# A change to a kernel

A Trainium2 kernel in raw Bass for eight cores. Each change is traced through the code before it is run; then its result is given, and at the end why.

## The inputs

The reference program's inputs, by name, type and shape, before any split over the cores:

~~~text
x: float32 [64, 64, 64, 32]
L0_conv_w1r: float32 [32, 32, 16, 16, 16]
L0_conv_w1i: float32 [32, 32, 16, 16, 16]
L0_conv_w2r: float32 [32, 32, 16, 16, 16]
L0_conv_w2i: float32 [32, 32, 16, 16, 16]
L0_conv_w3r: float32 [32, 32, 16, 16, 16]
L0_conv_w3i: float32 [32, 32, 16, 16, 16]
L0_conv_w4r: float32 [32, 32, 16, 16, 16]
L0_conv_w4i: float32 [32, 32, 16, 16, 16]
L1_conv_grid: float32 [12]
L1_conv_W: float32 [32, 8]
L2_conv_W: float32 [4, 3, 3, 32, 32]
L2_conv_b: float32 [4, 32]
L3_conv_W: float32 [32, 32, 32, 32]
~~~

## The kernel

This version passes the check below. Parts that the changes do not touch are left out, as marked.

~~~python
from contextlib import ExitStack
import concourse.bass as bass
from concourse import mybir
F32 = mybir.dt.float32
BF16 = mybir.dt.bfloat16
ALU = mybir.AluOpType
ACT = mybir.ActivationFunctionType
AX_X = mybir.AxisListType.X
D = H = W = 64
C = 32
G = 16
PAIR = 2
NP = D // PAIR
CORES = 8
OWN = D // CORES
OP = OWN // PAIR
PARTS = 2
PART_PAIRS = OP // PARTS
M = 16
KH = 2 * M
KHP = M + 1
KW = M
M3 = 32
KNOTS, BASES, ORDER = 12, 8, 3
# ... lines 25 to 35 left out
    def sb(self, name, shape, dt=F32):
        return self.ctx.enter_context(self.nc.sbuf_tensor(f"{self.tag}_{name}", shape, dt, side=self.side))
    def ps(self, name, cols=512):
        return self.ctx.enter_context(self.nc.psum_tensor(f"{self.tag}_{name}", [128, cols], F32))
    def sem(self, name):
        return self.ctx.enter_context(self.nc.semaphore(f"{self.tag}_{name}"))
# ... lines 42 to 97 left out
def row_variance_tensor(pe, st, i):
    pe.wait_ge(st.s_sq, i + 1)
    for d2 in range(PAIR):
        ins = pe.matmul(st.pv[:, d2 * 32:d2 * 32 + 32], st.var[:, d2, :],
# ... lines 102 to 110 left out
        self.avg_in = pl.sem("avg_in")
        self.minus_mean = [pl.sb(f"minus_mean{p}", [128, G]) for p in range(2)]
        self.dev = pl.sb("dev", [128, G, 2])
        self.dev2 = pl.sb("dev2", [128, G, 2])
        self.sq2 = pl.sb("sq2", [128, G, 2])
        self.ve = pl.sb("ve", [128, 2, G])
        self.turned = [pl.sb(f"turned{p}", [128, PAIR * G]) for p in range(2)]
        self.root = [pl.sb(f"root{p}", [128, PAIR]) for p in range(4)]
        self.rstd = pl.sb("rstd", [128, PAIR, 2 * G])
        self.mhalf = pl.sb("mhalf", [128, PAIR])
        self.avg = pl.sb("avg", [128, 128])
        self.pmv = pl.ps("pmv")[:, 0:2 * G]
        self.s_bn, self.s_ms, self.s_pmv = pl.sem("s_bn"), pl.sem("s_ms"), pl.sem("s_pmv")
        self.s_mean, self.s_dev, self.s_dev2 = pl.sem("s_mean"), pl.sem("s_dev"), pl.sem("s_dev2")
        self.s_sq2, self.s_sq = pl.sem("s_sq2"), pl.sem("s_sq")
        self.s_ve, self.s_turn, self.s_root = pl.sem("s_ve"), pl.sem("s_turn"), pl.sem("s_root")
        self.s_rstd, self.s_mh = pl.sem("s_rstd"), pl.sem("s_mh")
class Layer0:
    QUARTER = NP // 4
    RING, EARLY = 5, 4
    FIRST = RING + 2
    PIECES = 4
    ZBUFS = 4
    def __init__(self, nc, ctx, once, weights):
# ... lines 135 to 141 stand in the diff
        self.w_in = [pl.sem(f"w_in{p}") for p in range(self.FIRST)]
        self.fd, self.ed = pl.sb("fd", [128, 128]), pl.sb("ed", [128, 2, 128])
# ... lines 144 to 169 stand in the diff
        turn, slot = divmod(half - self.FIRST, self.RING)
        return slot, (half - self.FIRST if turn == 0 else half - self.RING), turn + 2
    def weights_of(self, half):
        slot = self.place(half)[0]
        return self.once[slot - self.RING] if slot >= self.RING else self.w_buf[slot]
    def load_weights(self, eng, half):
        eng.dma_start(self.weights_of(half)[:, :], self.weights[half]).then_inc(self.w_in[self.place(half)[0]], 16)
    def load_piece(self, eng, half, piece):
        eng.dma_start(self.weights_of(half)[piece::self.PIECES], self.weights[half][piece::self.PIECES]
                      ).then_inc(self.w_in[self.place(half)[0]], 16)
# ... lines 180 to 186 stand in the diff
        last, (once, turned) = l0.w_buf[l0.EARLY], l0.once
        X = [once[:, 0:ROW], once[:, ROW:2 * ROW], last[:, 0:ROW], last[:, ROW:2 * ROW], pl.sb("x4", [128, ROW])[:]]
# ... lines 189 to 195 stand in the diff
        P_z = [[pl.ps(f"pz{p}{half}") for half in range(2)] for p in range(2)]
        st = ForwardStats(pl)
        s_const = pl.sem("const")
        x_in = [pl.sem(f"x_in{p}") for p in range(BUFS)]
        z_out = l0.z_out
        s_xn = {"act": pl.sem("xn_act"), "pool": pl.sem("xn_pool")}
        s_h, s_rows, s_w, s_z = pl.sem("h"), pl.sem("rows"), pl.sem("w"), pl.sem("z")
        xv = x.rearrange("(n d) h w c -> n h d (w c)", d=PAIR)
        block = ctx.enter_context(nc.Block())
        STEPS = NP + 3
# ... lines 206 to 222 stand in the diff
                sp.dma_start(X[s % BUFS], xv[s]).then_inc(x_in[s % BUFS], 16)
            load(0)
            sp.dma_start(st.avg[:], consts["avg"]).then_inc(st.avg_in, 16)
            load(1)
            for dst, name in ((fh, "fh0"), (fw, "fw0")):
                sp.dma_start(dst[:], consts[name]).then_inc(s_const, 16)
            load(2)
            for s in range(STEPS):
                if s + 3 < NP:
                    if s + 3 >= BUFS:
                        for e in s_xn.values():
                            sp.wait_ge(e, s + 3 - BUFS + 1)
                    load(s + 3)
                if s == 4:
                    for dst, name in ((l0.fd, "fd0"), (l0.ed, "ed0"), (l0.diag, "diag8")):
                        sp.dma_start(dst[:], consts[name]).then_inc(l0.tables_in, 16)
                if NP - 2 <= s <= NP:
                    for e in s_xn.values():
                        sp.wait_ge(e, NP - 3)
                    for piece in ((0,), (1,), (2, 3))[s - NP + 2]:
                        l0.load_piece(sp, l0.EARLY, piece)
                if s == NP + 1:
                    for e in s_xn.values():
                        sp.wait_ge(e, NP)
                    l0.load_piece(sp, l0.RING, 0)
                if s >= 3:
# ... lines 249 to 268 stand in the diff
                lo, hi = BANKS[b]
                act.wait_ge(s_h, len(BANKS) * n + b + 1)
                if b == 0 and n >= 2:
                    act.wait_ge(s_w, n - 1)
                act.activation(rows[n % 2][:, lo:hi].rearrange("p g r n -> p (g r n)"),
                               P_h[b][:, 0:(hi - lo) * 2 * PAIR * KHP], ACT.Copy).then_inc(s_rows, 1)
            for s in range(NP + 1):
                if s >= 1:
                    keep_rows(s - 1, 0)
                if s < NP:
                    act.wait_ge(st.s_mean, s + 1)
                    if s >= 2:
                        act.wait_ge(s_h, len(BANKS) * (s - 1))
                    for g in range(ON_ACT):
                        ins = act.activation(XN[s % 2][:, g * 128:g * 128 + 128].rearrange("p (c w) -> p c w", c=2),
                                             X[s % BUFS].rearrange("p (w g c) -> p g c w", g=G, c=2)[:, g],
                                             ACT.Identity, bias=st.minus_mean[s % 2][:, g:g + 1])
                    ins.then_inc(s_xn["act"], 1)
                if s >= 1:
                    keep_rows(s - 1, 1)
                    keep_rows(s - 1, 2)
            store(act, NP - 1, (1,))
        @block.gpsimd
        def _(pool):
# ... lines 293 to 296 left out
                pool.tensor_tensor(st.root[n % 4][:], st.turned[n % 2][:, 0:PAIR], st.mhalf[:], ALU.pow).then_inc(st.s_root, 1)
            pool.memset(st.mhalf[:], -0.5).then_inc(st.s_mh, 1)
            pool.wait_ge(st.s_mh, 1)
            for n in range(NP):
                pool.wait_ge(st.s_mean, n + 1)
                if n >= 2:
                    pool.wait_ge(s_h, len(BANKS) * (n - 1))
                pool.tensor_tensor(XN[n % 2][:, ON_ACT * 128:].rearrange("p (g c w) -> p g c w", c=2, w=W),
                                   X[n % BUFS].rearrange("p (w g c) -> p g c w", g=G, c=2)[:, ON_ACT:],
                                   st.minus_mean[n % 2][:, ON_ACT:].unsqueeze(2).unsqueeze(3)
                                   .broadcast_to([128, G - ON_ACT, 2, W]), ALU.add).then_inc(s_xn["pool"], 1)
                if n >= 1:
                    root(n - 1)
            root(NP - 1)
        @block.vector
        def _(dve):
            def spectra(m):
                p = m % ZBUFS
                dve.wait_ge(st.s_root, m + 1)
                if m >= 1:
                    dve.wait_ge(s_z, 2 * m)
                for d2 in range(PAIR):
                    dve.transpose(st.rstd[:, d2], st.root[m % 4][:, d2:d2 + 1].broadcast_to([128, 2 * G])
                                  ).then_inc(st.s_rstd, 1)
# ... lines 321 to 329 stand in the diff
            for s in range(STEPS):
                k, m = s - 1, s - 3
                if s < NP:
                    dve.wait_ge(x_in[s % BUFS], 16 * (s // BUFS + 1))
                    xg = X[s % BUFS].rearrange("p (w g c) -> p g w c", g=G, c=2)
                    for g in range(G):
                        ins = dve.bn_stats(st.bn[s % 2][:, g, :], xg[:, g])
                    ins.then_inc(st.s_bn, 1)
                    dve.wait_ge(st.s_bn, s + 1)
                    dve.tensor_tensor(st.sums[:, 0], st.bn[s % 2][:, :, 1], st.bn[s % 2][:, :, 4], ALU.add).then_inc(st.s_ms, 1)
                if m >= 0:
                    spectra(m)
                if s <= NP:
                    dve.wait_ge(st.s_pmv, s + 1)
                if s < NP:
                    dve.tensor_tensor(st.dev[:, :, :], st.bn[s % 2][:, :, 1::3], st.pmv[:, 0:G].unsqueeze(2).broadcast_to([128, G, 2]),
                                      ALU.subtract).then_inc(st.s_dev, 1)
                if 0 <= k < NP:
                    if k >= 1:
                        dve.wait_ge(st.s_turn, k)
                    dve.tensor_scalar(st.ve[:], st.pmv[:, G:2 * G].unsqueeze(1).broadcast_to([128, 2, G]), 1.0 / W, EPS,
                                      ALU.mult, ALU.add).then_inc(st.s_ve, 1)
                if s < NP:
# ... lines 353 to 355 left out
                if 0 <= k < NP:
# ... lines 357 to 360 left out
                if s < NP:
# ... lines 362 to 370 left out
        def _(pe):
            pe.wait_ge(st.avg_in, 16)
            def averages(s):
                lo, hi = (0 if s < NP else G), (2 * G if s >= 1 else G)
                if s < NP:
# ... lines 376 to 382 left out
                pe.matmul(st.pmv[:, lo:hi], st.avg[:, :], st.sums[:].rearrange("p a g -> p (a g)")[:, lo:hi],
                          start=True, stop=True).then_inc(st.s_pmv, 1)
            def over_h(n, b):
# ... lines 386 to 390 left out
                lo, hi = BANKS[b]
                width = 2 * PAIR * KHP
                for g in range(lo, hi):
                    ins = pe.matmul(P_h[b][:, (g - lo) * width:(g - lo + 1) * width], XN[n % 2][:, g * 128:g * 128 + 128],
                                    fh[:, :], start=True, stop=True)
                ins.then_inc(s_h, 1)
            def over_w(n):
                pe.wait_ge(s_rows, len(BANKS) * (n + 1))
                if n >= 2:
                    pe.wait_ge(s_z, 2 * (n - 1))
                for half in range(2):
                    for ri in range(2):
                        ins = pe.matmul(P_z[n % 2][half][:, 0:8 * PAIR * KHP], fw[:, ri, :],
                                        rows[n % 2][:, half * 8:half * 8 + 8, ri], start=(ri == 0), stop=(ri == 1))
                ins.then_inc(s_w, 1)
            for s in range(NP + 2):
                if s <= NP:
                    averages(s)
                if s == 1:
                    pe.wait_ge(s_const, 32)
                if 1 <= s <= NP:
                    over_h(s - 1, 0)
                if s >= 2:
                    over_w(s - 2)
# ... lines 415 to 425 stand in the diff
        R = [pl.sb(f"r{p}", [128, 4, 2, C]) for p in range(2)]
        Y = [(pl, Places(nc, ctx, "B", side="right"))[p].sb(f"y{p}", [128, 2, 4, 4, C]) for p in range(2)]
        P_d = pl.ps("pd", 2 * 512)
        P_m = [pl.ps(f"pm{p}", 2 * 512) for p in range(2)]
        P_y = [pl.ps(f"py{p}") for p in range(2)]
        s_zero = [pl.sem(f"zero{p}") for p in range(2)]
        s_turned, s_f, s_mm, s_cross = pl.sem("turned"), pl.sem("f"), pl.sem("mm"), pl.sem("cross")
        s_r, s_b, s_y = pl.sem("r"), pl.sem("b"), pl.sem("y")
# ... lines 434 to 440 stand in the diff
            eng.wait_ge(s_f, kw + 1)
            if kw < 2:
                eng.wait_ge(s_zero[kw], 1)
            else:
                eng.wait_ge(s_mm, 4 * (kw - 1))
            for k4 in (share, 2 + share):
                for rq in range(4):
                    role, q = divmod(rq, 2)
                    to = (2 * q + role) * 32
                    copy(SZ[kw % 2][to:to + 32, k4, :, :, q, :], banks[k4 * 32:k4 * 32 + 32, :, rq]
# ... lines 451 to 458 stand in the diff
            for u in range(l0.FIRST, HALVES):
                before = l0.place(u)[1]
                sp.wait_ge(s_mm, before + 1)
                l0.load_weights(sp, u)
                if u == l0.FIRST + 2 * l0.RING:
                    keep.spread_taps(sp)
                if before > l0.RING:
                    for dst, src, sem in others[0:4]:
                        sp.dma_start(dst, src).then_inc(sem, 16)
                    others = others[4:]
# ... lines 469 to 481 stand in the diff
        @block.scalar
        def _(act):
            def copy(dst, src):
                return act.activation(dst, src, ACT.Copy)
            def keep_rows(t):
                kw, hh = divmod(t, 2)
                g, p = kw // 4, kw // 4 % 2
                act.wait_ge(s_b, t + 1)
                if g >= 2 and t % 8 == 0:
                    act.wait_ge(y_out[p], 64)
                copy(Y[p][:, hh, :, kw % 4], P_y[t % 2][:, 0:128].rearrange("p (k o) -> p k o", k=4)).then_inc(s_y, 1)
                if t % 8 == 7:
                    act.wait_ge(s_y, t + 1)
# ... lines 495 to 502 stand in the diff
                    operands(act, copy, 0, t // 2 + 1)
                if t >= 1:
                    keep_rows(t - 1)
            keep_rows(TILES - 1)
            for p in range(2):
                act.wait_ge(y_out[p], 128)
        @block.vector
        def _(dve):
            def sums(t, half):
                u = 2 * t + half
                dve.wait_ge(s_mm, u + 1)
                if u >= 1:
                    dve.wait_ge(s_r, u)
                dve.tensor_tensor(cross[:], P_m[half][:, :].rearrange("p (n b) -> p n b", b=8),
                                  l0.diag[:].unsqueeze(1).broadcast_to([128, 128, 8]), ALU.mult).then_inc(s_cross, 1)
                dve.wait_ge(s_cross, u + 1)
                if t >= 2:
                    dve.wait_ge(s_b, t - 1)
# ... lines 521 to 529 stand in the diff
                sums(t, 0)
                if t % 2 == 0 and t // 2 + 1 < KW:
                    operands(dve, lambda d, s: dve.tensor_copy(d, s), 1, t // 2 + 1)
                sums(t, 1)
                keep.make(dve, t)
# ... lines 535 to 541 stand in the diff
                for kg in range(KH // 4):
                    ins = pe.matmul(P_d[:, kg * 128:kg * 128 + 128],
                                    T[:, 4 * kg:4 * kg + 4].rearrange("p h c -> p (h c)"), l0.fd[:, :],
                                    start=True, stop=True)
                ins.then_inc(s_f, 1)
            def products(t, half):
                u = 2 * t + half
                kw, hh = divmod(t, 2)
                if hh == 0:
                    for e in range(2):
                        pe.wait_ge(s_keep[e], 8 * kw + 4 * (half + 1))
                pe.wait_ge(*l0.loaded(u))
                if u >= 2:
                    pe.wait_ge(s_cross, u - 1)
                w = l0.weights_of(u)[:].rearrange("p (k g s f) -> p k g s f", k=2, g=4, s=2)
                for k2 in range(2):
                    for s in range(2):
                        at = k2 * 512 + s * 256
                        for kg in range(4):
                            ins = pe.matmul(P_m[half][kg * 32:kg * 32 + 32, at:at + 256],
                                            SZ[kw % 2][:, 2 * half + k2, hh * 4 + kg, 2 * s:2 * s + 2]
                                            .rearrange("p r q b -> p (r q b)"), w[:, k2, kg, s],
                                            start=True, stop=True, tile_position=(0, kg * 32))
                ins.then_inc(s_mm, 1)
# ... lines 566 to 574 left out
            for t in range(TILES):
                products(t, 0)
                if t % 2 == 0 and t // 2 + 1 < KW:
# ... lines 578 to 582 left out
class LayerConstants:
    KG = KNOTS // 4
    def __init__(self, nc, ctx, while_made, consts, params):
        pl, tmp = Places(nc, ctx, "K", side="right"), Places(nc, while_made, "M", side="right")
        KG = self.KG
        self.consts, self.params = consts, params
# ... lines 589 to 615 left out
    def loads(self):
# ... lines 617 to 623 left out
        for dst, name in ((self.gh, "gh0"), (self.gw, "gw0"), (self.fh, "fh3"), (self.fw, "fw3"), (self.ident, "ident"),
                          (self.gavg, "gavg"), (self.gsum, "gsum"), (self.avg, "avg"), (self.var, "var"), (self.dc, "dc3")):
            jobs.append((dst[:], self.consts[name], self.s_const))
# ... lines 627 to 656 left out
    def conv_taps(self, dve):
# ... lines 658 to 662 left out
        for g in range(4):
            rows = slice(g * C, g * C + C)
            for dw in range(3):
                ins = dve.tensor_copy(self.WC[rows, :, g + 2 - dw, :], taps[rows, :, dw, :])
# ... lines 667 to 669 left out
    def conv_middle(self, dve):
        taps, rows = self.wsum[:].rearrange("q (a b o) -> q a b o", a=3, b=3), slice(3 * C, 4 * C)
# ... lines 672 to 676 left out
        places = self.BR[rows, :].rearrange("q (w c) -> q w c", c=C)
        for n, (lo, hi) in enumerate(((0, 1), (1, 17), (17, 18))):
            self.link(dve, dve.tensor_scalar(places[:, lo:hi], self.whole[rows, n].unsqueeze(1).broadcast_to([C, hi - lo, C]),
                                             -0.5, None, ALU.mult))
    def conv_bias(self, dve):
        for part in range(3):
            left_over = self.BT if part == 0 else self.rest
            self.link(dve, dve.tensor_copy(self.piece[:], left_over[:]))
            rows = slice(part * C, part * C + 1)
            self.link(dve, dve.tensor_copy(self.BR[rows, :].rearrange("q (w c) -> q w c", c=C),
                                 self.piece[rows, :].unsqueeze(1).broadcast_to([1, 18, C])))
            self.link(dve, dve.tensor_tensor(self.rest[:], left_over[:], self.piece[:], ALU.subtract))
    def knot_products(self, dve):
# ... lines 690 to 692 left out
        def gap(a, b):
            lo = KNOTS * a + b
            return flat[:, lo:lo + (KNOTS + 1) * (BASES - 1) + 1:KNOTS + 1]
# ... lines 696 to 715 left out
    def spline_weights(self, dve):
        mid = self.gk[:, MID:MID + 1]
        for k in range(4):
            rows, knots = slice(k * C, k * C + C), slice(k * self.KG, (k + 1) * self.KG)
            self.link(dve, dve.tensor_scalar(self.rel[rows], self.gk[rows, knots], mid[rows], None, ALU.subtract))
            self.link(dve, dve.tensor_scalar(self.far[rows], self.rel[rows], -1.0 if k < 2 else 1.0, None, ALU.mult))
            for g in range(self.KG):
                knot = k * self.KG + g
                self.link(dve, dve.tensor_scalar(self.CB[rows, g], self.ident[rows, rows], self.coef[rows, knot:knot + 1],
                                                 1.0 if k < 2 else -1.0, ALU.mult, ALU.mult))
                self.link(dve, dve.tensor_scalar(self.CA[rows, g], self.ident[rows, rows], self.coef[rows, knot:knot + 1],
                                                 self.far[rows, g:g + 1], ALU.mult, ALU.mult))
# ... lines 728 to 730 left out
def phase_images(nc, x, keep, conv3_w, images_dram, spectra3_dram, mixed_dram, out):
    with ExitStack() as ctx:
        pl = Places(nc, ctx, "C")
        KG = keep.KG
        gh, gw, fh, fw, ident, gavg, gsum = keep.gh, keep.gw, keep.fh, keep.fw, keep.ident, keep.gavg, keep.gsum
        SG, WC, BR, ones, CA, CB = keep.SG, keep.WC, keep.BR, keep.ones, keep.CA, keep.CB
        low, high, shut, dc = keep.low, keep.high, keep.shut, keep.dc
        mid, f0, slope0 = keep.gk[:, MID:MID + 1], keep.f0, keep.slope0
# ... lines 739 to 747 left out
        hw = pl.sb("rows", [128, 4 * 512])
        Z = [pl.sb(f"z{p}", [128, G, PAIR * M3]) for p in range(2)]
# ... lines 750 to 753 left out
        st = RowStats(pl, P_s, keep.avg, keep.var)
# ... lines 755 to 772 left out
        z_out = [pl.sem(f"z_out{p}") for p in range(2)]
# ... lines 774 to 781 left out
        first_in, first_pool = [[pl.sem(f"{name}{b}") for b in range(4)] for name in ("first_in", "first_pool")]
# ... lines 783 to 791 left out
        TURNS, GROUPS = M3 // 4, M3 // 8
# ... lines 793 to 812 left out
        def first(i):
            return i == 0
        def last(i):
# ... lines 816 to 820 left out
        for i in range(OP):
            if not end(i):
                TAKEN.append(("back0", i + 2, 2))
            if not first(i):
# ... lines 825 to 827 left out
            if last(i):
                TAKEN.append(("mix3", 0, 2))
            if not first(i):
                TAKEN.append(("spectra3", i - 1, 2))
        TAKEN += [("mix3", 2, 2), ("rows3", OP - 1, 4), ("spectra3", OP - 1, 2)]
        TURN_OF = {(what, i): sum(t[2] for t in TAKEN[:at]) for at, (what, i, _) in enumerate(TAKEN)}
# ... lines 834 to 856 left out
        def copied(eng, i, b):
            if i == 0:
                eng.wait_ge(first_in[b], 16 * (11 if b == 0 else ON_SP))
# ... lines 860 to 863 left out
        def copies(eng, i, lo, hi, at, cols, sem):
            for k, w4 in [divmod(n, 4) for n in range(lo, hi)]:
                eng.dma_start(TT[k * C:k * C + C, w4, at:at + cols], XT[i % 3][w4 * C:w4 * C + C, at:at + cols]
                              ).then_inc(sem, 16)
        def store_z(eng, i, p, channels):
# ... lines 869 to 871 left out
            for c2 in channels:
                for ri in range(2):
                    lo = c2 * 64 + ri * 32
                    at = i % PART_PAIRS * PAIR * M3
                    eng.dma_start(spectra3_dram[i // PART_PAIRS, :, :, c2, ri, at:at + PAIR * M3],
                                  Z[p][lo:lo + 32]).then_inc(z_out[p], 16)
        def load_spectra3(eng, e, u, turns, bands):
            for p in range(2):
                eng.wait_ge(z_out[p], 64 * (e + 1))
# ... lines 881 to 883 left out
        def store_mixed(eng, e, rows):
# ... lines 885 to 890 left out
            for j in rows:
                eng.dma_start(dst3[e, j], GS[e][j * 32:j * 32 + 32].rearrange("q s t o -> q s (t o)")
                              ).then_inc(mixed_out[e], 16)
        def load_mixed(eng, i, images):
            eng.wait_ge(mixed_out[i // PART_PAIRS], 16 * 4)
            at = i % PART_PAIRS * PAIR
            for d2 in images:
                for ri in range(2):
                    eng.dma_start(IM3[i][d2 * 64 + ri * 32:d2 * 64 + ri * 32 + 32].rearrange("p (k n) -> p k n", k=4),
                                  mixed_dram[i // PART_PAIRS, :, :, ri, at + d2]).then_inc(im3_in[i], 16)
        @block.sync
        def _(sp):
            def load(i):
                if later(i):
                    sp.wait_ge(ring, bank_of("turn", i - 2, 3)[2])
                for d2 in range(PAIR):
                    sp.dma_start(IM[i % 2][d2 * 64:d2 * 64 + 64], images_dram[i * PAIR + d2].rearrange("r k f -> (r k) f")
# ... lines 908 to 921 left out
            for b in range(4):
                copies(sp, 0, 0, 6 if b == 0 else ON_SP, b * 512, 512, first_in[b])
# ... lines 924 to 933 left out
            for d2 in range(PAIR):
                sp.wait_ge(s_y, 4 * OP)
                sp.dma_start(gh[d2 * 64:d2 * 64 + 64], keep.consts["gh3"]).then_inc(table3_in, 16)
            sp.dma_start(gw3[:], keep.consts["gw3"]).then_inc(table3_in, 16)
# ... lines 938 to 960 left out
        def _(pool):
            pool.memset(st.mhalf[:, :, :], -0.5).then_inc(st.s_mh, 1)
            pool.wait_ge(st.s_mh, 1)
            def channel_root(i):
                pool.wait_ge(s_ve1, i + 1)
                if not first(i):
# ... lines 967 to 986 left out
            for i in range(OP):
                if not last(i):
# ... lines 989 to 993 left out
                if not first(i):
# ... lines 995 to 997 left out
        def _(act):
            def rows_back(i):
                for l in range(2):
                    k, before, use = bank_of("back0", i, l)
                    act.wait_ge(ring, use)
                    if l == 0 and not first(i):
# ... lines 1004 to 1014 left out
            def rows3(i, parts):
                for l in parts:
                    k, before, use = bank_of("rows3", i, l)
                    act.wait_ge(ring, use)
                    if l == 0 and not first(i):
# ... lines 1020 to 1026 left out
            def square(i, n):
                if n >= 4 or not first(i):
# ... lines 1029 to 1044 left out
            def rows3_back(i):
                for b2 in range(2):
# ... lines 1047 to 1049 left out
                    for d2 in range(PAIR):
                        act.activation(AI3[i % 2][:, 8 * b2:8 * b2 + 8].rearrange("q g (h d) -> q (g h) d", d=PAIR)
                                       [:, :, d2], H3[b2][d2][:, :], ACT.Copy).then_inc(s_ai3, 1)
# ... lines 1053 to 1056 left out
            copies(act, 0, 6, 11, 0, 512, first_in[0])
            turned(1, (0, 1, 2, 3))
            for i in range(OP):
                for n in range(TILES):
# ... lines 1061 to 1063 left out
                    if n in (5, 6, 7) and not first(i):
                        after_conv(i - 1, {5: (0,), 6: (1, 2), 7: (3,)}[n])
                    if n in (9, 10) and not first(i):
# ... lines 1067 to 1069 left out
                    if n == 11 and last(i):
# ... lines 1071 to 1086 left out
        def _(dve):
# ... lines 1088 to 1096 left out
            def normalise(i):
# ... lines 1098 to 1101 left out
                for d2 in range(PAIR):
                    for half in range(2):
                        ins = dve.bn_stats(bn1[:, d2, half * 6:half * 6 + 6], xi[:, d2, half * 8:half * 8 + 8])
# ... lines 1105 to 1125 left out
            def scale_in(i):
# ... lines 1127 to 1135 left out
                for d2 in range(PAIR):
                    dve.tensor_scalar(xi[:, d2], xi[:, d2], middle[:, d2:d2 + 1], rstd1[:, d2:d2 + 1],
                                      ALU.subtract, ALU.mult).then_inc(s_tn, 1)
            def spectra(i):
                p = i % 2
                if later(i):
                    dve.wait_ge(z_out[p], 64 * (i // 2))
# ... lines 1143 to 1146 left out
                for l in range(2):
                    k, before, use = bank_of("spectra3", i, l)
                    dve.wait_ge(ring, use)
                    dve.tensor_tensor(Z[p][:, l * 8:l * 8 + 8].rearrange("q g (d h) -> q g d h", d=PAIR),
# ... lines 1151 to 1153 left out
            def clamp(i, n):
# ... lines 1155 to 1157 left out
                if n >= 3 or not first(i):
# ... lines 1159 to 1161 left out
            def add_spline(i, b):
# ... lines 1163 to 1169 left out
                for d2 in range(PAIR):
                    dve.scalar_tensor_tensor(ub[:, d2], ui[:, d2], slope[p][:, d2:d2 + 1], xi[:, d2], ALU.add,
                                             ALU.mult).then_inc(s_ub, 1)
                dve.wait_ge(s_sum, TILES * i + KG * b + KG)
                for d2 in range(PAIR):
                    dve.wait_ge(s_ub, 8 * i + 2 * b + d2 + 1)
                    dve.scalar_tensor_tensor(xi[:, d2], fi[:, d2], level[p][:, d2:d2 + 1], ub[:, d2], ALU.add, ALU.add,
                                             accum_out=sum2[:, b, d2:d2 + 1]).then_inc(s_x2, 1)
            def signs(i):
# ... lines 1179 to 1181 left out
                if not first(i):
# ... lines 1183 to 1198 left out
            for i in range(OP):
                if not first(i):
                    add_spline(i - 1, 3)
                if not last(i):
                    normalise(i + 1)
                if not first(i):
                    signs(i - 1)
                if not last(i):
# ... lines 1207 to 1210 left out
                if not last(i):
# ... lines 1212 to 1214 left out
                if not last(i):
# ... lines 1216 to 1219 left out
                if not first(i):
# ... lines 1221 to 1227 left out
                if not first(i):
# ... lines 1229 to 1232 left out
                if not first(i):
                    row_stats_end(dve, st, i - 1, (i - 1) % 2)
                if not last(i):
                    for n in range(3):
                        clamp(i + 1, n)
                if not first(i):
                    spectra(i - 1)
# ... lines 1240 to 1244 left out
            spectra(OP - 1)
# ... lines 1246 to 1256 left out
        def _(pe):
            def back0(i):
# ... lines 1259 to 1263 left out
                for g in range(8):
                    for ri in range(2):
                        for d2 in range(PAIR):
                            rows = slice(d2 * 64, d2 * 64 + 64)
                            ins = pe.matmul(PB[d2][ri * 64:ri * 64 + 64, g * 64:g * 64 + 64], IM[i % 2][rows, g::8],
                                            gh[rows, ri * 64:ri * 64 + 64], start=True, stop=True,
                                            tile_position=(d2 * 64, ri * 64))
                            if g == 7 and ri == 1:
# ... lines 1272 to 1283 left out
            def turn(i, blocks):
                if blocks[0] == 0:
                    pe.wait_ge(s_x1, 4 * i + 4)
                for b in blocks:
# ... lines 1288 to 1290 left out
                    for n in range(4):
                        at = (4 * b + n) * 128
                        ins = pe.transpose(PB[k][:, n * 128:n * 128 + 128], X[i % 2][:, at:at + 128], ident[:, :])
                    ins.then_inc(ring, 1)
            def mean1_tensor(i):
                pe.wait_ge(s_ms1, i + 1)
                if not first(i):
# ... lines 1298 to 1302 left out
            def conv(i, b):
                if b == 0:
                    pe.wait_ge(s_sg, i + 1)
                lo, bank = b * 512, block_bank("x3", i, b)
                for blk in range(max(4 * b - 1, 0), min(4 * b + 5, 16)):
                    c0 = max((4 * blk - 1) * C, lo)
                    c1 = min((4 * blk + 5) * C, lo + 512)
                    off = (4 * blk - 1) * C
                    for dh in range(3):
                        pe.matmul(bank[:, c0 - lo:c1 - lo], SG[:, blk, PAIR * dh:PAIR * dh + 128],
# ... lines 1313 to 1317 left out
            def forward3(i, parts):
                if parts[0] == 0:
                    pe.wait_ge(s_x3, 4 * i + 4)
                for l in parts:
                    k, before, use = bank_of("rows3", i, l)
                    pe.wait_ge(free[k], before)
                    for n in range(8):
                        at = (8 * l + n) * W
                        for ri in range(2):
                            ins = pe.matmul(PB[k][ri * 64:ri * 64 + 64, n * 64:n * 64 + 64], X3[i][:, at:at + W],
                                            fh[:, ri * 64:ri * 64 + 64], start=True, stop=True, tile_position=(0, ri * 64))
                    ins.then_inc(ring, 1)
            def forward3_w(i, l):
# ... lines 1331 to 1340 left out
                for d2 in range(PAIR):
                    ins = pe.matmul(PB[k][:, d2 * M3:512:PAIR * M3], dc[:, d2], st.ms[:, l * 8:l * 8 + 8],
                                    start=False, stop=True, skip_group_check=True)
                ins.then_inc(ring, 1)
            def turn_back(i, b):
                pe.wait_ge(s_x2, 8 * i + 2 * b + 2)
                block_free(pe, "x3", i, b)
                for n in range(4):
                    at = (4 * b + n) * 128
                    ins = pe.matmul(block_bank("x3", i, b)[:, n * 128:n * 128 + 128], XT[i % 3][:, at:at + 128], ident[:, :],
                                    start=(n == 0), stop=False, is_transpose=True, skip_group_check=True)
                ins.then_inc(s_t, 1)
            def add_up(i, n):
                b, g = n // KG, n % KG
                squared(pe, i, n)
                if g == 0 and (n > 0 or not first(i)):
# ... lines 1357 to 1362 left out
                if g == 0 and (n > 0 or not first(i)):
# ... lines 1364 to 1371 left out
            def mix3(e, u):
# ... lines 1373 to 1381 left out
                for t in range(2):
                    for h in range(M3):
                        at, row = (t * TURNS + h // 4) * C, h % 4 * 32
                        ins = pe.matmul(bank[row:row + 32, at:at + C],
                                        XD[:, 2 * u + t].rearrange("q k n h -> q (k n) h")[:, :, h], WD[2 * u + t][:, h],
                                        start=True, stop=True, tile_position=(0, row))
                ins.then_inc(s_mix if e else ring, 1)
            def over_h3(i, b2):
# ... lines 1390 to 1400 left out
                for g in range(8):
                    for ri in range(2):
                        for d2 in range(PAIR):
                            rows, part = slice(d2 * 64, d2 * 64 + 64), slice(ri * 64, ri * 64 + 64)
                            ins = pe.matmul(H3[b2][d2][part, g * 64:g * 64 + 64], IM3[i][rows, 8 * b2 + g::16],
                                            gh[rows, part], start=True, stop=True, tile_position=(d2 * 64, ri * 64))
                            if g == 7 and ri == 1:
# ... lines 1408 to 1429 left out
            for i in range(OP):
                for n in range(TILES):
                    add_up(i, n)
                    if n == 0 and not first(i):
# ... lines 1434 to 1436 left out
                    if n == 1 and not last(i):
                        mean1_tensor(i + 1)
                    if n == 1 and not first(i):
                        turn_back(i - 1, 1)
                        turn_back(i - 1, 2)
                    if n == 2 and not last(i):
                        variance1_tensor(i + 1)
                    if n == 2 and not first(i):
                        conv(i - 1, 0)
                    if n == 3 and not first(i):
                        conv(i - 1, 1)
                        conv(i - 1, 2)
                    if n == 4 and not first(i):
# ... lines 1450 to 1453 left out
                    if n in (6, 7) and not first(i):
                        forward3(i - 1, {6: (0, 1), 7: (2, 3)}[n])
                    if n == 8 and not first(i):
# ... lines 1457 to 1459 left out
                    if n in (8, 9) and last(i):
                        mix3(0, n - 8)
                    if n == 9 and not first(i):
                        row_variance_tensor(pe, st, i - 1)
                    if n == 10 and not first(i):
# ... lines 1465 to 1503 left out
def tables():
    import numpy as np
    kd = np.r_[0:M, -M:0]
    n = np.arange(D)
    full = 2 * D - 1
# ... lines 1509 to 1516 left out
    ch, sh = cis(np.arange(KHP), n, full)
    ck, sk = cis(np.r_[0:M, -1:-M - 1:-1], n, full)
    c, s = cis(kd, n, full)
    back = inverse_rows(c, s).reshape(2, 2, 2, M // 2, 2, D)
    depth_back = np.zeros((4, 2, 2, M // 2, 2, 4, 4, D))
    for kg in range(4):
        depth_back[kg, :, :, :, :, kg, :2] = back.transpose(0, 2, 3, 1, 4, 5)
    depth_back = depth_back.reshape(128, 2, 4, 2, 2, D).transpose(0, 1, 2, 3, 5, 4)
    out = {"fh0": forward_rows(ch, sh, sc), "gh0": np.tile(inverse_rows(ck, sk), (2, 1)), "ed0": depth_back}
    fre = np.concatenate([c.T, s.T])
    fim = np.concatenate([-s.T, c.T])
    roles = np.stack([np.stack([fre, fim], -1), np.stack([-fim, fre], -1)], 1)
    depth = roles.reshape(128, 2, 2, 2, 8, 2).transpose(0, 1, 3, 2, 5, 4).reshape(128, 128)
    quarter, at, part = np.meshgrid(np.arange(4), np.arange(D // 4), np.arange(2), indexing="ij")
    out["fd0"] = np.zeros((128, 128))
    out["fd0"][4 * (D // 4 * part + at) + quarter] = depth[part * D + quarter * (D // 4) + at]
    cw, sw = cis(np.arange(KW), n, full)
# ... lines 1534 to 1536 left out
    weight = np.where(np.arange(KW) == 0, 1.0, 2.0)[:, None] * sc
    out["gw0"] = np.concatenate([np.einsum("kw,oq->kowq", weight * t, np.eye(4)).reshape(64, 256) for t in (cw, -sw)])
    k3 = np.arange(M3)
    c3, s3 = cis(k3, n, H)
    out["fh3"] = forward_rows(c3, s3)
    out["gh3"] = inverse_rows(c3, s3)
    out["fw3"] = np.stack([np.stack([c3, -s3]), np.stack([s3, c3])]).transpose(0, 3, 1, 2).reshape(128, 64)
    weight = np.where(k3 == 0, 1.0, 2.0)[:, None] / (H * W)
    order = k3.reshape(M3 // 4, 4).T.reshape(-1)
    out["gw3"] = np.concatenate([np.einsum("kw,oq->kowq", (weight * t)[order], two).reshape(64, 128) for t in (c3, -s3)])
    image = np.kron(np.ones((64, 64)), np.eye(2))
    out["avg"] = image / 128
    out["var"] = np.stack([np.repeat((np.arange(128) % 2 == d)[:, None], 128, 1) / (H * W * 2.0)
                           for d in range(2)], 1)
    group = (np.arange(128) % 32) // 2
    same = (group[:, None] == group[None, :]).astype(float)
    out["gavg"] = same / 32
    out["gsum"] = same / (H * W * 2.0)
    out["ident"] = np.eye(128)
    out["dc3"] = np.zeros((128, PAIR, 128))
    for d in range(PAIR):
        out["dc3"][d::PAIR, d, 0::64] = -H * W / 128
    out["diag8"] = (np.arange(128)[:, None] % 8 == np.arange(8)[None, :]).astype(float)
    return {k: np.ascontiguousarray(v, dtype=np.float32) for k, v in out.items()}
# ... lines 1561 to 1567 stand in the diff
    params = (args["L1_conv_grid"], args["L1_conv_W"], args["L2_conv_W"], args["L2_conv_b"])
    with ExitStack() as kept:
# ... lines 1570 to 1578 stand in the diff
    import numpy as np
    tiles = np.empty((KW, 2, 2, 2, 2, 2, 2, G // 2, 2, 4, 2, C, M // 2), np.float32)
    for n in range(4):
        dh, hh = divmod(n, 2)
        for role, part in enumerate("ri"):
            w = np.asarray(inputs[f"L0_conv_w{n + 1}{part}"])
            if hh == 1:
                w = w[:, :, :, ::-1]
            w = w.reshape(2, G // 2, 2, C, 2, M // 2, 4, 2, 2, KW)
            tiles[:, hh, :, :, role, :, :, :, :, :, dh] = w.transpose(9, 7, 4, 0, 2, 1, 8, 6, 3, 5)
    return tiles.reshape(4 * KW, 128, 4096)
def kernel(**inputs):
    import numpy as np
    import concourse.bacc as bacc
    from concourse.bass_utils import run_bass_kernel_spmd
    nc = bacc.Bacc("TRN2", target_bir_lowering=False, num_devices=1)
    arrays, args, consts = {}, {}, {}
    def shared(key, name, array):
        arrays[name] = array
        return nc.dram_tensor(name, array.shape, F32, kind="ExternalInput").ap()
    for key in _WHOLE:
        args[key] = shared(key, f"in_{key}", np.ascontiguousarray(inputs[key]))
    args["L0_conv_w"] = shared("L0_conv_w", "in_L0_conv_w", weight_tiles(inputs))
    args["L3_conv_W"] = shared("L3_conv_W", "in_L3_conv_W", np.ascontiguousarray(
        np.asarray(inputs["L3_conv_W"]).reshape(M3, M3 // 4, 4, C, C).transpose(1, 2, 3, 0, 4).reshape(M3 // 4, 128, M3 * C)))
    args["x_own"] = nc.dram_tensor("in_x_own", (OWN, H, W, C), F32, kind="ExternalInput").ap()
    tabs = tables()
    inverse_depth = tabs.pop("ed0")
    for name, table in tabs.items():
        consts[name] = shared(name, f"table_{name}", table)
    consts["ed0"] = nc.dram_tensor("table_ed0", (128, 2, 128), F32, kind="ExternalInput").ap()
    out = nc.dram_tensor("out_y", (OWN, H, W, C), F32, kind="ExternalOutput").ap()
    build(nc, args, consts, out)
    in_maps = []
    for core in range(CORES):
# ... lines 1614 to 1618 left out
~~~

## The check

Each version is built for the chip and then run in the instruction-level simulator with its race detector on. The run must end, and the outputs must be finite and agree with the reference within bounds. A version can fail by a data race, a semaphore race, a deadlock, NaN or inf, wrong values, a read of memory that it has not written, or a refusal by the build. The simulator fills memory that was never written with NaN and refuses most reads of bytes that still belong to an earlier tile. The race detector takes semaphore waits and drains, with what follows from them, as order. Queue order serves between TensorE's matmuls and transposes, except in the row-tile case below; on another engine it does not order a compute instruction's write after an earlier compute instruction's read, whatever the distance. It also counts as data races, when nothing orders them, two engines on one PSUM bank and 32-partition quadrant, reads included; two matmuls from different row tiles of one tiling mode into one bank and quadrant; and two Pool instructions in which different Q7 cores both read or both write the same 16 partitions, the cores being counted from each operand's start partition. A wait on an engine's compute instruction covers its earlier compute instructions. Most reads of SBUF or PSUM bytes last written under another tensor's name are refused, padding included.

## Change 1, to the kernel above

~~~diff
--- before.py
+++ after.py
@@ -135,7 +135,6 @@
         pl = Places(nc, ctx, "L0")
         self.weights = weights
         self.modes = pl.sb("modes", [128, KW * 1024])
-        self.modes_in, self.first_in, self.rest_in = pl.sem("modes_in"), pl.sem("first_in"), pl.sem("rest_in")
         self.w_buf = [pl.sb(f"w{p}", [128, 4096]) for p in range(self.RING)]
         right = Places(nc, once, "L0", side="right")
         self.once = [right.sb(f"once{p}", [128, 4096]) for p in range(self.FIRST - self.RING)]
@@ -144,26 +143,12 @@
         self.diag = pl.sb("diag", [128, 8])
         self.tables_in = pl.sem("tables_in")
         self.z_out = [pl.sem(f"z_out{p}") for p in range(self.ZBUFS)]
-        self.read = 0
-    def read_back(self, eng, spectra_dram, lo, hi, cut=0, cuts=1):
+    def row_of(self, image, ri):
+        quarter, at = divmod(image, D // 4)
+        return 4 * (ri * D // 4 + at) + quarter
+    def all_in(self, eng, pairs):
         for p in range(self.ZBUFS):
-            eng.wait_ge(self.z_out[p], 64 * ((hi + self.ZBUFS - 1 - p) // self.ZBUFS))
-        quarter, width = lo // self.QUARTER, KW * 1024 // cuts
-        rows = PAIR * (hi - lo)
-        at, many = 0, 2 * rows
-        eng.dma_start(self.modes[4 * at + quarter:4 * (at + many - 1) + quarter + 1:4, cut * width:(cut + 1) * width],
-                      spectra_dram[quarter].rearrange("r d h k f -> (r d) (h k f)")
-                      [at:at + many, cut * width:(cut + 1) * width]).then_inc(self.modes_in, 16)
-        self.read += 1
-    def read_few(self, eng, spectra_dram, lo, hi, ri, first, last, sem):
-        for p in range(self.ZBUFS):
-            eng.wait_ge(self.z_out[p], 64 * ((hi + self.ZBUFS - 1 - p) // self.ZBUFS))
-        quarter, many = lo // self.QUARTER, PAIR * (hi - lo)
-        at = ri * D // 4 + PAIR * (lo % self.QUARTER)
-        start = 4 * at + quarter
-        dst = self.modes[start:start + 4 * (many - 1) + 1:4, :].rearrange("p (a f) -> p a f", a=4)
-        src = spectra_dram[quarter].rearrange("r d h k f -> (r d) (h k f)")[at:at + many].rearrange("p (a f) -> p a f", a=4)
-        eng.dma_start(dst[:, :, first * 256:last * 256], src[:, :, first * 256:last * 256]).then_inc(sem, 16)
+            eng.wait_ge(self.z_out[p], 128 * ((pairs + self.ZBUFS - 1 - p) // self.ZBUFS))
     def place(self, half):
         if half < self.FIRST:
             return half, None, 1
@@ -180,7 +165,7 @@
     def loaded(self, half):
         slot, _, times = self.place(half)
         return self.w_in[slot], 16 * (self.PIECES + times - 1)
-def phase_forward(nc, x, consts, spectra_dram, l0):
+def phase_forward(nc, x, consts, l0):
     with ExitStack() as ctx:
         pl = Places(nc, ctx, "A")
         BUFS = 5
@@ -189,7 +174,7 @@
         XN = [turned[:, p * ROW:(p + 1) * ROW] for p in range(2)]
         rows = [pl.sb(f"rows{p}", [128, G, 2, PAIR * KHP]) for p in range(2)]
         ZBUFS = l0.ZBUFS
-        Z = [pl.sb(f"z{p}", [128, PAIR, 2, KHP, G // 2]) for p in range(ZBUFS)]
+        Z = [pl.sb(f"z{p}", [128, PAIR, KHP, 2, G // 2]) for p in range(ZBUFS)]
         fh = pl.sb("fh", [128, 2 * PAIR * KHP])
         fw = pl.sb("fw", [128, 2, 128])
         P_h = [pl.ps(f"ph{b}") for b in range(3)]
@@ -206,17 +191,18 @@
         BANKS = [(0, 6), (6, 11), (11, 16)]
         ON_ACT = 8
         PIECE_AT = {2 + 7 * i // 4: divmod(i, l0.PIECES) for i in range(l0.EARLY * l0.PIECES)}
-        READ_AT = {hi + 4 + cut: (hi - l0.QUARTER, hi, cut) for hi in (8, 16, 24) for cut in range(4)}
         def store(eng, n, signs):
-            p, (quarter, at) = n % ZBUFS, divmod(n, l0.QUARTER)
+            p = n % ZBUFS
             eng.wait_ge(s_z, 2 * (n + 1))
             for sign in signs:
                 for ri in range(2):
                     lo = sign * 64 + ri * 32
-                    dst = spectra_dram[quarter, ri, at * PAIR:(at + 1) * PAIR, :, :, sign * 128:sign * 128 + 128]
-                    eng.dma_start(dst.rearrange("d a k f -> k (d a) f"),
-                                  Z[p][lo:lo + 32, :, :, sign:sign + M].rearrange("k d a h g -> k (d a) (h g)")
-                                  ).then_inc(z_out[p], 16)
+                    for d2 in range(PAIR):
+                        row = l0.row_of(n * PAIR + d2, ri)
+                        dst = l0.modes[row:row + 1, :].rearrange("o (k f) -> o k f", k=32)
+                        eng.dma_start(dst[:, :, sign * 256:sign * 256 + 256],
+                                      Z[p][lo:lo + 32, d2, sign:sign + M].rearrange("k h a g -> k (h a g)")
+                                      ).then_inc(z_out[p], 16)
         @block.sync
         def _(sp):
             def load(s):
@@ -249,20 +235,9 @@
                     store(sp, s - 3, (0, 1) if s - 3 < NP - 1 else (0,))
                 if s in PIECE_AT:
                     l0.load_piece(sp, *PIECE_AT[s])
-                if s in READ_AT:
-                    lo, hi, cut = READ_AT[s]
-                    l0.read_back(sp, spectra_dram, lo, hi, cut, 4)
-                if s == NP:
-                    for ri in range(2):
-                        for k in (0, KW // 2):
-                            l0.read_few(sp, spectra_dram, NP - 8, NP - 4, ri, k, k + KW // 2, l0.modes_in)
-                            l0.read += 1
                 if s == NP + 1:
-                    for ri in range(2):
-                        for k in (0, KW // 2):
-                            l0.read_few(sp, spectra_dram, NP - 4, NP - 2, ri, k, k + KW // 2, l0.modes_in)
-                            l0.read += 1
                     l0.load_piece(sp, l0.RING, 1)
+            l0.all_in(sp, NP - 2)
         @block.scalar
         def _(act):
             def keep_rows(n, b):
@@ -321,9 +296,9 @@
                 dve.wait_ge(st.s_rstd, PAIR * (m + 1))
                 dve.wait_ge(s_w, m + 1)
                 if m >= ZBUFS:
-                    dve.wait_ge(z_out[p], 64 * (m // ZBUFS))
+                    dve.wait_ge(z_out[p], 128 * (m // ZBUFS))
                 for half in range(2):
-                    dve.tensor_tensor(Z[p][:, :, half].rearrange("p d h g -> p g d h"),
+                    dve.tensor_tensor(Z[p][:, :, :, half].rearrange("p d h g -> p g d h"),
                                       P_z[m % 2][half][:, 0:8 * PAIR * KHP].rearrange("p (g d h) -> p g d h", g=8, d=PAIR),
                                       st.rstd[:, :, half * 8:half * 8 + 8].rearrange("p d g -> p g d").unsqueeze(3)
                                       .broadcast_to([128, 8, PAIR, KHP]), ALU.mult).then_inc(s_z, 1)
@@ -415,11 +390,10 @@
                 if 1 <= s <= NP:
                     over_h(s - 1, 1)
                     over_h(s - 1, 2)
-def phase_depth(nc, l0, keep, spectra_dram, images_dram):
+def phase_depth(nc, l0, keep, images_dram):
     with ExitStack() as ctx:
         pl = Places(nc, ctx, "B")
         TILES, HALVES = 2 * KW, 4 * KW
-        READS = l0.read
         T = pl.sb("t", [128, KH, C])
         SZ = [pl.sb(f"sz{p}", [128, 4, 8, 4, 2, 8]) for p in range(2)]
         cross = pl.sb("cross", [128, 128, 8])
@@ -434,7 +408,8 @@
         s_keep = [pl.sem(f"keep{e}") for e in range(2)]
         y_out = [pl.sem(f"y_out{p}") for p in range(2)]
         block = ctx.enter_context(nc.Block())
-        spectra = l0.modes[:].rearrange("p (a k h g) -> p k a h g", k=KW, a=4, g=8)
+        spectra = l0.modes[:].rearrange("p (c k h a g) -> p k c h a g", c=2, k=KW, a=2, g=8)
+        spread = T[:].rearrange("p h (a c g) -> p c h a g", a=2, c=2)
         banks = P_d[:].rearrange("p (kh rq n m) -> p kh rq n m", kh=8, rq=4, m=8)
         dst = images_dram.rearrange("d r (h g k) (w f) -> w g (d r) h k f", h=2, g=4, w=KW // 4)
         def operands(eng, copy, share, kw):
@@ -451,8 +426,6 @@
                          ).then_inc(s_keep[share], 1)
         @block.sync
         def _(sp):
-            l0.read_few(sp, spectra_dram, NP - 2, NP, 0, 0, 2, l0.first_in)
-            l0.read_few(sp, spectra_dram, NP - 2, NP, 0, 2, KW, l0.rest_in)
             for half, piece in ((l0.RING, 2), (l0.RING, 3), *((l0.RING + 1, n) for n in range(l0.PIECES))):
                 l0.load_piece(sp, half, piece)
             others = keep.loads()
@@ -469,13 +442,11 @@
         @block.gpsimd
         def _(pool):
             pool.memset(SZ[1][:], 0.0).then_inc(s_zero[1], 1)
-            pool.wait_ge(l0.modes_in, 16 * READS)
-            pool.wait_ge(l0.first_in, 32)
+            l0.all_in(pool, NP)
             for kw in range(1, KW):
-                if kw == 2:
-                    pool.wait_ge(l0.rest_in, 32)
                 pool.wait_ge(s_f, kw)
-                pool.tensor_copy(T[:].rearrange("p h (a g) -> p a h g", a=4), spectra[:, kw]).then_inc(s_turned, 1)
+                for c in range(2):
+                    pool.tensor_copy(spread[:, c], spectra[:, kw, c]).then_inc(s_turned, 1)
                 if kw == 4:
                     pool.wait_ge(s_mm, l0.FIRST)
                     keep.clear(pool)
@@ -495,8 +466,6 @@
                     for kg in range(4):
                         act.dma_start(dst[g, kg], Y[p][kg * 32:kg * 32 + 2 * OWN].rearrange("p h k w o -> p h k (w o)")
                                       ).then_inc(y_out[p], 16)
-            l0.read_few(act, spectra_dram, NP - 2, NP, 1, 0, 2, l0.first_in)
-            l0.read_few(act, spectra_dram, NP - 2, NP, 1, 2, KW, l0.rest_in)
             operands(act, copy, 0, 0)
             for t in range(TILES):
                 if t % 2 == 0 and t // 2 + 1 < KW:
@@ -521,9 +490,9 @@
                 dve.tensor_reduce(R[t % 2][:, 2 * half:2 * half + 2].rearrange("p k s o -> p (k s o)"), cross[:],
                                   AX_X, ALU.add).then_inc(s_r, 1)
             dve.memset(SZ[0][:], 0.0).then_inc(s_zero[0], 1)
-            dve.wait_ge(l0.modes_in, 16 * READS)
-            dve.wait_ge(l0.first_in, 32)
-            dve.tensor_copy(T[:].rearrange("p h (a g) -> p a h g", a=4), spectra[:, 0]).then_inc(s_turned, 1)
+            l0.all_in(dve, NP)
+            for c in range(2):
+                dve.tensor_copy(spread[:, c], spectra[:, 0, c]).then_inc(s_turned, 1)
             dve.wait_ge(l0.tables_in, 48)
             operands(dve, lambda d, s: dve.tensor_copy(d, s), 1, 0)
             for t in range(TILES):
@@ -535,7 +504,7 @@
         @block.tensor
         def _(pe):
             def transform(kw):
-                pe.wait_ge(s_turned, kw + 1)
+                pe.wait_ge(s_turned, 2 * kw + 2)
                 if kw >= 1:
                     for e in range(2):
                         pe.wait_ge(s_keep[e], 8 * kw)
@@ -1561,7 +1530,6 @@
 def build(nc, args, consts, out):
     def scratch(name, shape):
         return nc.dram_tensor(name, shape, F32).ap()
-    spectra = scratch("spectra", [4, 2, D // 4, 2, 32, 256])
     images = scratch("images", [OWN, 2, KH, KW * C])
     spectra3 = scratch("spectra3", [PARTS, M3, G, 2, 2, PART_PAIRS * PAIR * M3])
     mixed = scratch("mixed", [PARTS, M3, 4, 2, PART_PAIRS * PAIR, M3 // 4 * C])
@@ -1570,9 +1538,9 @@
         with ExitStack() as ctx:
             with ExitStack() as once:
                 l0 = Layer0(nc, ctx, once, args["L0_conv_w"])
-                phase_forward(nc, args["x"], consts, spectra, l0)
+                phase_forward(nc, args["x"], consts, l0)
             keep = LayerConstants(nc, kept, ctx, consts, params)
-            phase_depth(nc, l0, keep, spectra, images)
+            phase_depth(nc, l0, keep, images)
         phase_images(nc, args["x_own"], keep, args["L3_conv_W"], images, spectra3, mixed, out)
 _WHOLE = ["x", "L1_conv_grid", "L1_conv_W", "L2_conv_W", "L2_conv_b"]
 def weight_tiles(inputs):
~~~

### Trace

1. The diff in order.
- Layer0 drops `modes_in`, `first_in`, `rest_in`, `read_back`, `read_few` and `read`. It gains `row_of(image, ri)` and `all_in(eng, pairs)`, with 128 per pair on `z_out`.
- `phase_forward` loses `spectra_dram`. `Z` becomes `[128, PAIR, KHP, 2, G // 2]`.
- `READ_AT` goes. `store` writes `l0.modes` directly, with eight DMAs per pair.
- The SP loop loses the read-backs and ends in `l0.all_in(sp, NP - 2)`.
- DVE's wait becomes `128 * (m // ZBUFS)`, and the Z view indexes `half` in dim 3.
- `phase_depth` gets new `spectra` and `spread` views. The SP and ACT reads go.
- Pool and DVE use `all_in(..., NP)` and two copies per kw. PE waits `2 * kw + 2`.
- `build` drops the DRAM scratch.

2. Rows. `row_of` gives `4 * (ri * D // 4 + at) + quarter`, with D // 4 = 16. Image 0, ri 0 gives row 0. Image 33, ri 1 has quarter 2 and at 1, giving 4·17+2 = 70. Image 63, ri 1 gives 4·31+3 = 127. Table `fd0` uses `4 * (D // 4 * part + at) + quarter`, the same map. The 64 images times two parts hit each of the 128 rows once.

3. Columns. The destination is `"o (k f) -> o k f", k=32`, so f = 512, and sign selects 256 of them. The source `Z[p][lo:lo + 32, d2, sign:sign + M]` is [32, 16, 2, 8], flattened to 256. A column is therefore k32·512 + sign·256 + h16·16 + half·8 + g. The reader splits it as (c 2, k 16, h 32, a 2, g 8): c·8192 + kw·512 + h·16 + a·8 + g. With k32 = 16c + kw and h = 16·sign + h16, the two are equal. Each row is filled by 32·2·256 = 16384 floats, all of `KW * 1024`, so no byte of `modes` stays unwritten.

4. Does T get the old order? Before, the modes columns were (half, k32, 256), so the old a of 4 was 2·half + c, and T's column was (2·half + c)·8 + g. `spread` is `(a c g)`: a·16 + c·8 + g, with a = half. The two orders are identical. The c = 0 copy fills columns 0–7 and 16–23, and c = 1 fills 8–15 and 24–31, so together they fill T without overlap.

5. Is the DVE write of Z right? `Z[p][:, :, :, half]` has shape [128, 2, 17, 8] in p d h g, turned to p g d h. It matches `P_z` viewed as p g d h with 8, 2, 17. The Z size is 2·17·2·8 = 544 floats, as before. Three free dims remain.

6. Is the new DMA legal? It goes from SBUF to SBUF, fp32 on both sides, from SP and ACT, with no cast. The destination names one partition in dim 0 and steps 512 elements within the row; the source has 32 partitions in dim 0. The Trainium skill (DMA: Bandwidth & Descriptors) says that partitions come only from dim 0, and both sides comply. The shapes [1,32,256] and [32,256] differ in rank. The kernel's `load` already pairs `X[s % BUFS]`, [128, 2048], with `xv[s]`, [64, 2, 2048], so a differing rank with an equal element count is accepted there. Each last-dim run is 256 contiguous floats, so few descriptors arise.

7. Counts on `z_out`. A pair makes 2 signs · 2 ri · 2 d2 = 8 DMAs, or 128. For m = 4, DVE waits for 128 on `z_out[0]`, which is pair 0 whole. For m = 18, it waits for 512 on `z_out[2]`, pairs 2, 6, 10 and 14. For m = 31, it waits for 896 on `z_out[3]`, seven pairs. Pair m's own stores follow `s_z`, so they cannot fill those counts early. `all_in(NP)` gives 128·8 = 1024 on each of the four, including pair 31's four DMAs from SP and four from ACT.

8. SP's `all_in(sp, NP - 2)`: p = 0 gives 33//4 = 8, p = 1 gives 8, p = 2 gives 31//4 = 7, and p = 3 gives 30//4 = 7. Could pair 30's increments meet the 896 on `z_out[2]`? Its stores follow `s_z` of m = 30, which itself follows DVE's wait for 896 there. Pair 31 stands likewise on `z_out[3]`. Those increments come strictly after 896, so the wait is unambiguous.

9. Does memory reuse race with stores still reading Z after the first block? From the common left base, A holds x4 at 0–8192, rows0 and rows1 (4352 B each) to 16896, then Z0 to 19072, Z1 to 21248, Z2 to 23424 and Z3 to 25600. B holds T at 0–4096, SZ0 to 12288, SZ1 to 20480, cross to 24576 and R to 26624. Pool's first `memset(SZ[1][:])` covers Z0 and part of Z1. Their last pairs, 28 and 29, are exactly those in SP's final `all_in`, before the block closes. Z2 and Z3, still read by pairs 30 and 31, lie under cross and R. Both are first written in DVE's `sums`, after `l0.all_in(dve, NP)`. The removed reads carried waits that covered this, and the added ones replace them.

10. What did the SP and ACT waits in `phase_depth` guard besides? SP now loads its first weight pieces without waiting for pairs 30 and 31. Those go to weight slots, while Z and `modes` are elsewhere. ACT's first `operands` waits `s_f >= 1`, which follows PE's transform and hence both DVE copies after `all_in`. Neither engine touches `modes` directly.

11. `s_turned`. DVE raises it to 2, and PE's transform(0) waits for 2. Pool for kw = 1 first waits `s_f >= 1`, then raises it to 4, and PE waits for 4. At kw = 8 the value is 18, and at kw = 15 it is 32. Each value has one possible source, because Pool is held by `s_f`. The two Pool copies overwrite T only after PE's reads for kw − 1, and both use partitions 0–127, so each Q7 core keeps to its own sixteen. Pool reads `modes` after its own `all_in(pool, NP)`, so even c = 1 at kw = 1 is covered.

12. Could a cycle arise? DVE's m = 4 needs pair 0's store. SP issues it at s = 3 after `s_z >= 2`, and its load of X before it waits only on earlier `s_xn`. At s = 34 SP stores pair 31's sign 0, and ACT stores sign 1 after its loop. SP's last wait concerns pairs through 29 only. Everything drains.

13. Names: no printed line still uses `modes_in`, `rest_in`, `l0.first_in`, `read_few` or `spectra_dram`; `phase_images` has its own `first_in`. Space does not grow. The riskiest access is Pool's memset of SZ1 over Z0 and Z1 while stores may be in flight, and `l0.all_in(sp, NP - 2)` closes it. Layout, counts and order agree, so the forecast is a pass; the rest of the risk is in unprinted lines.

Verdict before the run: it passes the check (chance of passing: 87 in 100).

### Result

The version passed the check. It also gave the right result on a Trainium2 chip.

## Why change 1 passed

A near version failed with a data race:

~~~text
RaceCondition: Single-core race (core 0)
WRITE(B_sz1) without proper synchronization with prior op READ(A_z0) that updates L0_z_out0 to 912, but this WRITE only waited on L0_z_out0 >= 896. The prior op is SDMA packets on HWDGE queue of SP (qSPDynamicHW) engines 0,1,2,3,4,5,6,7,8,9,10,11,12,13,14,15 (#280 on engine 0).
Prior Instruction I-419 :  SP DMACopy wait:S[A_z]>=58 out=[dt.float32@L0_modes_set+573440:[[16384, 1], [512, 32], [1, 256]]] in=[dt.float32@A_z0_set:[[544, 32], [1, 1], [1, 256]]] queue=qSPDynamicHW mode=Copy oob_is_err=True cce_op=AluOpType.bypass single_packet=False ant_dge_precooked=False  update:S[L0_z_out0]+=16
[cut]
~~~

From that version to this one:

~~~diff
--- before.py
+++ after.py
@@ -238,4 +238,5 @@
                 if s == NP + 1:
                     l0.load_piece(sp, l0.RING, 1)
+            l0.all_in(sp, NP - 2)
         @block.scalar
         def _(act):
~~~

The weak spot is buffer reuse between the blocks. `store` reads `Z` by DMA while the next block's tensors lie on the same bytes. By the printed allocation order, `sz1` spans bytes 12288 to 20480 of the left side. It covers `z0` (16896 to 19072) and part of `z1`. Pool clears it with `pool.memset(SZ[1][:], 0.0)` before its own `l0.all_in(pool, NP)`.

The near version lacked only `l0.all_in(sp, NP - 2)`, and its message names this pair. The read waited for `S[A_z]>=58`, so it is pair 28, and it takes `L0_z_out0` to 912. The write had only 896 = 128 · 7 behind it, the count of DVE's `128 * (m // ZBUFS)` at m = 28, which covers pairs up to 24.

The added line waits for 1024, 1024, 896 and 896 on the four semaphores, so pairs 28 and 29 have left `z0` and `z1` before SP leaves the block. `z2` and `z3` lie under `cross` and `R`, which DVE first writes after `l0.all_in(dve, NP)`.

The near version shows that the end of the block that issued a DMA does not order its read of `z0` before the next block's write. The Trainium skill's page on DMA bandwidth and descriptors says that only the full completion count means that all of a DMA's data has landed, and the added line waits for that count.

The trace in hindsight. The forecast was right. Step 9 decided it. Its byte map puts `sz1` over `z0` and part of `z1`, and it ties them to pairs 28 and 29 and to SP's final wait; the near version's message confirms this for `z0` and pair 28. Steps 7 and 8 recount correctly: 1024 for `all_in` with NP, and 1024, 1024, 896, 896 for NP - 2. Steps 2 to 4 also hold; the message's offset 573440 = 35 · 16384 is the row that `row_of` gives for image 56. The pass confirms step 6's inference that the builder takes the differing shapes. Step 9's map rests partly on the left-out default side of `Places`.

To carry over. When a change makes DMAs read on-chip buffers up to the end of a block, map the next block's tensors onto those bytes. For each first write that comes before that block's own waits, check that the last DMAs' full counts were awaited.
